# A change to a kernel

A Trainium2 kernel in raw Bass. Each change is traced through the code before it is run; then its result is given, and at the end why.

## The inputs

The reference program's inputs, by name, type and shape:

~~~text
x: float32 [6250, 128]
src: int32 [100000]
dst: int32 [100000]
edge_attr_32: float32 [100000, 32]
edge_weight: float32 [100000]
L0_gnn_W1: float32 [128, 128]
L0_gnn_b1: float32 [128]
L0_gnn_W2: float32 [128, 1]
L0_gnn_b2: float32 [1]
L0_gnn_W4: float32 [128, 128]
L0_gnn_b4: float32 [128]
L1_gnn_W0: float32 [128, 128]
L1_gnn_b0: float32 [128]
L1_gnn_W1: float32 [128, 128]
L1_gnn_b1: float32 [128]
L1_gnn_attention: float32 [2, 4, 32]
L1_gnn_scale: float32 [2, 4, 32]
L1_gnn_offset: float32 [2, 4, 32]
L2_gnn_Wq: float32 [128, 128]
L2_gnn_bq: float32 [128]
L2_gnn_Wk: float32 [128, 128]
L2_gnn_bk: float32 [128]
L2_gnn_Wv: float32 [128, 128]
L2_gnn_bv: float32 [128]
L2_gnn_We: float32 [32, 8]
L2_gnn_be: float32 [8]
L2_gnn_Wo: float32 [128, 128]
L2_gnn_bo: float32 [128]
L2_gnn_ln1_g: float32 [128]
L2_gnn_ln1_b: float32 [128]
L2_gnn_W1: float32 [128, 512]
L2_gnn_b1: float32 [512]
L2_gnn_W2: float32 [512, 128]
L2_gnn_b2: float32 [128]
L2_gnn_ln2_g: float32 [128]
L2_gnn_ln2_b: float32 [128]
L3_gnn_W1: float32 [128, 128]
L3_gnn_a_src1: float32 [4, 32]
L3_gnn_a_dst1: float32 [4, 32]
L3_gnn_b1: float32 [128]
L3_gnn_W2: float32 [128, 128]
L3_gnn_a_src2: float32 [4, 32]
L3_gnn_a_dst2: float32 [4, 32]
L3_gnn_b2: float32 [128]
~~~

## The kernel

This version passes the check below. Parts that the changes do not touch are left out, as marked.

~~~python
import concourse.bass as bass
from concourse import mybir
from contextlib import ExitStack
F32 = mybir.dt.float32
I32 = mybir.dt.int32
BF16 = mybir.dt.bfloat16
ALU = mybir.AluOpType
ACT = mybir.ActivationFunctionType
AX = mybir.AxisListType
N = 6250
E = 100000
D = 128
P = 128
CH = 784
EP = P * CH
B = 14
NG = CH // B
IT = NG // 2
# ... lines 19 to 21 left out
KG = NB // KB
# ... lines 23 to 29 left out
ROW = 132
ITEM = 138
TURN = {0: 0, 2: 1, 3: 2, 4: 3}
HEADS = [1, 4, 8, 4, 4]
HD1 = [129, 33, 17, 33, 33]
FW = [h * d for h, d in zip(HEADS, HD1)]
GW = [256, 136, 264, 136, 136]
VO = [128, 0, 128, 0, 0]
SW = [129, 136, 144, 136, 136]
ZW = [ROW, ROW, ROW, 4, 4]
GMAX, SMAX = max(GW), max(SW)
# ... lines 41 to 44 left out
class Steps:
    def __init__(self, sem, start=0):
        self.sem, self.count = sem, start
    def add(self, by=1):
        self.count += by
    def value(self):
        return self.count
def build(nc, a, out):
    with ExitStack() as ctx:
        def sb(name, shape, dt=F32):
            return ctx.enter_context(nc.sbuf_tensor(name, shape, dt))
        def sem(name):
            return ctx.enter_context(nc.semaphore(name))
# ... lines 58 to 72 left out
        dstf = sb("dstf", [P, 2, B, ROW])
        sums = sb("sums", [P, 2 * B * SMAX])
        msg = sb("msg", [P, B * max(FW)])
# ... lines 76 to 79 left out
        cont = sb("cont", [P, CH])
# ... lines 81 to 111 left out
        df = sb("df", [P, 8 * (B + 1)])
# ... lines 113 to 117 left out
        fixr = sb("fixr", [P, SMAX])
        fixm = sb("fixm", [P, 4, 8])
        fixk = sb("fixk", [P, 16])
        zrow = sb("zrow", [P, ROW])
# ... lines 122 to 130 left out
        zsts = [rows[:, o + k * KB * ROW:o + (k + 1) * KB * ROW] for k in range(ZS)]
# ... lines 132 to 135 left out
        dflat = dstf[:, :, :, :].rearrange("p s b d -> p (s b d)")
        hT = dflat[:, 0:4 * KB * P].rearrange("p (c n) -> p c n", c=4)
        sflat = small[:, :, :].rearrange("p a b -> p (a b)")
# ... lines 139 to 142 left out
        def hot(tile, at, w):
            half = B * w // 2
            return tile[:, at:at + half].bitcast(BF16).rearrange("p (b w) -> p b w", b=B)
        def hot_turned(tile, at, w):
            half = B * w // 2
            return tile[:, at:at + half].bitcast(BF16).rearrange("p (w b) -> p w b", b=B)
# ... lines 149 to 157 left out
        ex = df
# ... lines 159 to 174 left out
        lowT = msg[0:LB, 0:7 * P // 2].bitcast(BF16).rearrange("r (b c) -> r b c", b=7)
        zeros = sums[:, 0:B * ROW]
# ... lines 177 to 203 left out
        lows = [hot(msg, s * ntile // 2, P) for s in range(2)]
# ... lines 205 to 213 left out
        psA = ctx.enter_context(nc.psum_tensor("psA", [P, 4096], F32))
        psMf = psA[:, 0:2048]
        psM = psMf.rearrange("p (a b) -> p a b", b=512)
        psT = psA[:, 2048:3072]
        psX = psA[:, 3072:4096]
        msgp = psA[:, 0:B * max(FW)]
        gated = psA[:, 2 * D:(B + 2) * D]
        exq = psA[:, B * max(FW):B * max(FW) + 8 * (B + 1)]
# ... lines 222 to 227 stand in the diff
        seenf = psA[:, seen_at:seen_at + CH]
        seen = seenf.rearrange("p (w b) -> p w b", b=16)
        earlier = psA[:, seen_at + CH:seen_at + CH + P]
        nodep = psA[:, seen_at + CH + P:seen_at + CH + P + 1]
        lowg = psA[:, seen_at + CH + P + 1:seen_at + CH + P + 1 + 7 * B]
        RANKS = [(0, 10, 3072), (10, B, 3584)]
        cells = psA[:, 3968:3968 + NB]
        dcells = psM[:, 3, 0:NB]
        AR = 11
        msg_at = [j * ROW for j in range(AR)] + [1536 + j * ROW for j in range(B - AR)]
        w2p = psA[:, 2048 + B * D:2048 + B * D + D]
# ... lines 239 to 254 left out
        attr_ready = sem("attr_ready")
        sort_open = sem("sort_open")
        payload_ready = sem("payload_ready")
        held_copied = sem("held_copied")
        ones_ready = sem("ones_ready")
        keys_in = sem("keys_in")
        sorted_landed = [sem(f"sorted_landed{k}") for k in range(3)]
        sorted_used = sem("sorted_used")
# ... lines 263 to 268 stand in the diff
        zeroed = sem("zeroed")
        slim_zeroed = sem("slim_zeroed")
        zero_tile = sem("zero_tile")
        pool_const = sem("pool_const")
        consts = sem("consts")
        ends_ready = sem("ends_ready")
        endsT_ready = sem("endsT_ready")
        ends_copied = sem("ends_copied")
# ... lines 277 to 315 left out
        dve_step = sem("dve_step")
# ... lines 317 to 319 left out
        dst_landed = [sem(f"dst_landed{s}") for s in range(2)]
        dst_used = sem("dst_used")
# ... lines 322 to 326 left out
        scores_ready = sem("scores_ready")
        weights_ready = sem("weights_ready")
        sums_ready = sem("sums_ready")
        sums_saved = [sem(f"sums_saved{s}") for s in range(2)]
# ... lines 331 to 366 left out
        n_stage = sem("n_stage")
# ... lines 368 to 374 left out
        zfirst_in = sem("zfirst_in")
# ... lines 376 to 379 left out
        def grp(it):
            return bass.ds(it * KB, KB)
# ... lines 382 to 398 left out
        def _(sp):
            for q, by in ((rows_used, 2), (sums_saved[0], 16), (sums_saved[1], 16),
                          (dst_used, 2), (attr_turned, 2), (attr_copied, 1), (ebias_done, 1), (ebias_kept, 1),
# ... lines 402 to 441 left out
            wide = spread_wide.rearrange("(p c) d -> p c d", c=CH)
            for g in range(NG):
                sp.dma_start(wide[:, g * B:(g + 1) * B, :].rearrange("p b d -> p (b d)"), zeros).then_inc(zeroed, 16)
# ... lines 445 to 450 left out
            sp.dma_start(states_by_width[129][EP:EP + 1, :], sflat[0:1, 0:129]).then_inc(empty_rows, 16)
            sp.dma_start(states_by_width[144][EP:EP + 1, :], sflat[0:1, 0:144]).then_inc(empty_rows, 16)
            sp.dma_start(states_by_width[136][EP:EP + 1, :], sflat[0:1, 144:280]).then_inc(empty_rows, 16)
# ... lines 454 to 475 left out
            for ph in range(6):
                if ph < 5:
                    for g in range(KG if ph else 0):
                        sp.wait_ge(n_stage, KG * ph + g + 1)
# ... lines 480 to 482 left out
                        sp.dma_start(dst_table[ph].rearrange("(b p) w -> p b w", p=P)[:, grp(g), :],
                                     zslot(ph, g)[:, 0:KB * ZW[ph]].rearrange("p (b w) -> p b w", b=KB)).then_inc(dtab_saved, 16)
                else:
                    for g in range(KG - 1):
                        sp.wait_ge(n_stage, KG * ph + g + 1)
                        sp.dma_start(out[0:(NB - 1) * P, :].rearrange("(b p) w -> p b w", p=P)[:, grp(g), :],
                                     X[:, grp(g), :]).then_inc(outp, 16)
                    sp.wait_ge(n_stage, KG * 6)
# ... lines 491 to 504 left out
                view = spread[ph].rearrange("(p c) d -> p c d", c=CH)
# ... lines 506 to 509 left out
                if ZW[ph] == 4:
                    sp.dma_start(dflat[:, 0:CH * 4], view.rearrange("p c d -> p (c d)")).then_inc(slim_in, 16)
                if ZW[ph] == ROW:
                    for g in range(NG):
                        sp.wait_ge(dst_used, g + 1 + ph * NG)
                        sp.dma_start(dstf[:, g % 2, :, :].rearrange("p b d -> p (b d)"),
                                     view[:, g * B:(g + 1) * B, :].rearrange("p b d -> p (b d)")).then_inc(dst_landed[g % 2], 16)
# ... lines 517 to 521 left out
                if ph == 1:
                    for s in range(2):
                        sp.wait_ge(sort_out[s], 16 * B * IT)
# ... lines 525 to 536 left out
        def _(pool):
# ... lines 538 to 574 left out
            def spread_rows(ph, g):
                pool.wait_ge(n_stage, KG * ph + g + 1)
# ... lines 577 to 581 left out
            for ph in range(6):
# ... lines 583 to 587 left out
                ahead = 4 if ph == 3 else 3
# ... lines 589 to 601 left out
                pool.indirect_dma_start(zrow[:, 0:ZW[ph]], None, dst_table[ph][:, :],
                                        bass.IndirectOffsetOnAxis(ap=fixi[:, 0:1], axis=0)).then_inc(zfirst_in, 16)
# ... lines 604 to 616 left out
                else:
                    pool.wait_ge(tab_saved, 16 * KG * (TURN[ph] + 1))
                    for it in range(IT):
                        for s in range(2):
                            g = it * 2 + s
                            pool.wait_ge(idx_staged, g + (1 + TURN[ph] * (NG + 2)))
                            pool.wait_ge(rows_used, g + (1 + TURN[ph] * NG))
# ... lines 624 to 629 left out
                    for s in range(2):
                        pool.wait_ge(sums_saved[s], 16 + 16 * IT * (TURN[ph] + 1))
# ... lines 632 to 636 left out
                pool.indirect_dma_start(states[ph][:, :], bass.IndirectOffsetOnAxis(ap=fixi[:, k:k + 1], axis=0),
                                        fixr[:, 0:SW[ph]], None).then_inc(fix_out, 16)
                pool.wait_ge(fix_out, 16 * (ph + 1))
        @block.tensor
        def _(pe):
# ... lines 642 to 655 left out
            pe.matmul(dcells, ident[:, :], zrow[:, 0:NB], start=False, stop=True, skip_group_check=True).then_inc(dhist_done, 1)
# ... lines 657 to 716 left out
            for ph in range(5):
                def turn_x(tile, ready, count):
# ... lines 719 to 721 left out
                    pe.wait_ge(n_xT, xt.value())
                def project(k):
                    if k >= 3:
                        pe.wait_ge(n_stage, KG * ph + k - 2)
# ... lines 726 to 731 left out
                def table_rows(k):
# ... lines 733 to 735 left out
                    if k:
                        pe.wait_ge(n_stage, KG * ph + k)
# ... lines 738 to 741 left out
                if ph == 3:
                    pe.wait_ge(bias3f_ready, 1)
                    project(0)
                    for k in range(KG):
                        turn_x(x1s[k % 2], x1_ready, k + 1)
                        for i in range(8):
                            if i >= 2:
                                gel.add()
                                pe.wait_ge(n_gelu, gel.value())
# ... lines 751 to 759 left out
                        pe.wait_ge(n_gelu, gel.value())
# ... lines 761 to 767 left out
                for g in range(KG if ph != 3 else 0):
                    free = KG * ph + g
                    if ph == 1:
                        if g:
                            pe.wait_ge(n_evict, g)
                        else:
                            pe.wait_ge(bias3_ready, 1)
                            pe.wait_ge(n_stage, KG)
                        for b in range(KB):
                            pe.matmul(mm256[:, b, :], onesb[:, :], bias3[:, :], start=b % 2 == 0, stop=False, skip_group_check=True)
                    if ph:
                        x.add()
                        pe.wait_ge(n_x, x.value())
                    turn(KB, lambda b: t1[:, b, 0:D] if ph else X[:, g * KB + b, :]).then_inc(n_t, 1)
                    xt.add()
                    pe.wait_ge(n_xT, xt.value())
                    w = 256 if ph < 3 else 136
                    if free and ph != 1:
                        pe.wait_ge(n_stage, free)
# ... lines 787 to 797 left out
                if ph == 1:
# ... lines 799 to 803 left out
                    for it in range(IT):
                        for s in range(2):
                            g = it * 2 + s
                            pe.wait_ge(attr_landed[s], it * 48 + 48)
# ... lines 808 to 819 left out
                H, F, d1 = HEADS[ph], FW[ph], HD1[ph]
                last = sums[:, (B + B - 1) * SW[ph]:2 * B * SW[ph]]
                pe.wait_ge(sums_ready, NG * (ph + 1))
                if ph == 0:
                    pe.matmul(psX[:, 0:F], chains[0][:, :], last[:, 0:F], start=True, stop=True).then_inc(st_carry, 1)
# ... lines 825 to 840 left out
        def _(act):
# ... lines 842 to 854 left out
            def save_first_tables(g):
                act.wait_ge(n_stage, g + 1)
                act.dma_start(table[0].rearrange("(b p) w -> p b w", p=P)[:, grp(g), :],
                              stage[:, 0:KB * GW[0]].rearrange("p (b w) -> p b w", b=KB)).then_inc(tab_saved, 16)
                act.dma_start(dst_table[0].rearrange("(b p) w -> p b w", p=P)[:, grp(g), :],
                              zslot(0, g)[:, 0:KB * ZW[0]].rearrange("p (b w) -> p b w", b=KB)).then_inc(dtab_saved, 16)
            act.wait_ge(endsT_ready, 1)
            act.activation(endT, psX[0:NB, 128:128 + P], ACT.Copy).then_inc(ends_copied, 1)
            def low_digits():
                act.wait_ge(lowT_done, 1)
                act.activation(lowT[:, 0:4, :].rearrange("r b c -> r (b c)"), psT[0:LB, 0:512], ACT.Copy)
                act.activation(lowT[:, 4:7, :].rearrange("r b c -> r (b c)"), psT[0:LB, 512:7 * P], ACT.Copy).then_inc(lowT_copied, 1)
            def source_ends():
                act.wait_ge(ends1_T, 1)
                act.wait_ge(ends_saved, 16)
                act.activation(endT, psT[0:NB, 0:P], ACT.Copy).then_inc(ends1_copied, 1)
            def payloads():
# ... lines 872 to 874 left out
                for g in range(NG):
                    s, ce = g % 2, slice(g * B, (g + 1) * B)
                    act.wait_ge(dst_used, 2 + NG + g + 1)
# ... lines 878 to 881 left out
                    act.activation(payload[:, s, :, ROW:ROW + 4], heldS[:, :, D:ROW], ACT.Copy).then_inc(held_copied, 1)
                    act.activation(payload[:, s, :, ITEM - 2], ew[:, ce], ACT.Copy)
                    act.activation(payload[:, s, :, ITEM - 1], src[:, ce], ACT.Copy).then_inc(payload_ready, 1)
            def sorted_pass():
                n = 4 * (B + 1)
                def exponentials(g):
                    act.wait_ge(scores_ready, NG + g + 1)
                    act.activation(exqs[g % 2], df[:, 0:n], ACT.Exp).then_inc(weights_ready, 1)
                def scale_tail(g):
                    act.wait_ge(weighed, g + 1)
                    for j in range(AR, B):
                        for h in range(4):
                            w = h * (B + 1) + j + 1
                            m = act.activation(psA[:, msg_at[j] + 33 * h:msg_at[j] + 33 * (h + 1)], srows[g % 3][:, j + 1, 33 * h:33 * (h + 1)],
                                               ACT.Copy, scale=exqs[g % 2][:, w:w + 1])
                    m.then_inc(tail_scaled, 1)
                exponentials(0)
                for g in range(NG):
                    scale_tail(g)
                    act.wait_ge(attr_turned, g + 3)
                    act.activation(attrT[:, 0:3 * P], psT[:, 0:3 * P], ACT.Copy)
                    act.activation(attrT[0:64, 3 * P:4 * P], psT[0:64, 3 * P:4 * P], ACT.Copy).then_inc(attr_copied, 1)
# ... lines 904 to 909 left out
            t = Steps(n_t)
            aq = Steps(n_act)
            ff = Steps(n_ff)
            for ph in range(6):
                def turned(how=ACT.Copy):
                    t.add()
                    act.wait_ge(n_t, t.value())
                    act.activation(xT[:, 0:512], psT[:, 0:512], how)
                    act.activation(xT[:, 512:KB * P], psT[:, 512:KB * P], how).then_inc(n_xT, 1)
                def exponentials(g):
                    act.wait_ge(exp_asked, KG * (ph - 4) + g + 1)
                    act.activation(small[:, 4 - 2 * (g % 2), 0:56], small[:, 3 - 3 * (g % 2), 0:56], ACT.Exp).then_inc(exp_done, 1)
                def call(o_ap, i_ap, f, **kw):
                    aq.add()
                    act.wait_ge(n_act, aq.value())
# ... lines 925 to 944 left out
                def evict(g):
                    act.wait_ge(n_mm, KG + g + 1)
                    z3 = zslot(1, g)[:, 0:KB * ROW].rearrange("p (b w) -> p b w", b=KB)
# ... lines 948 to 953 left out
                    act.activation(msg[:, 0:KB * D].rearrange("p (b d) -> p b d", d=D), mm256[:, :, 0:D], ACT.Relu).then_inc(n_evict, 1)
                def normed(g):
# ... lines 956 to 958 left out
                    m.then_inc(n_stage, 1)
                def features(g):
# ... lines 961 to 967 left out
                    if ph == 4:
# ... lines 969 to 971 left out
                        act.wait_ge(n_stage, KG * ph + g + 1)
                        act.activation(aux[:, grp(g), 0:D], mm256[:, :, 0:D], ACT.Copy).then_inc(own_kept, 1)
# ... lines 974 to 981 left out
                    if ph in (1, 2):
                        act.activation(X[:, grp(g), :], t1[:, :, 0:D], ACT.Copy).then_inc(n_kept, 1)
                def keep(g):
                    turned()
                    act.activation(X[:, grp(g), :], yq, ACT.Copy).then_inc(n_kept, 1)
                if ph == 3:
                    turned()
                    inner(0)
                    for k in range(KG):
                        turned()
                        for i in range(8):
# ... lines 993 to 995 left out
                            act.wait_ge(n_ff, ff.value())
# ... lines 997 to 1023 left out
                if ph == 5:
                    normed(KG - 1)
                    continue
                H, d1, F, W = HEADS[ph], HD1[ph], FW[ph], SW[ph]
                if ph == 1:
                    payloads()
                    sorted_pass()
                else:
                    act.wait_ge(rows_used, 2 + TURN[ph] * NG)
                    for s in range(2):
                        act.activation(idx[:, s, :], src[:, s * B:(s + 1) * B], ACT.Copy).then_inc(idx_staged, 1)
# ... lines 1035 to 1047 stand in the diff
                            act.wait_ge(weights_ready, g + 1)
                            for j in range(B):
                                at = (s * B + j) * GW[0] + D
                                m = act.activation(gated[:, j * D:(j + 1) * D], rows[:, at:at + D], ACT.Copy, scale=wt[:, s, j:j + 1])
                                if j in MSG_PARTS[:-1]:
                                    m.then_inc(msg_ready, 1)
# ... lines 1054 to 1060 stand in the diff
                            m = act.activation(S3[:, :, F:F + H].rearrange("p b h -> p h b"), mx3[:, :, 1:B + 1], ACT.Copy)
                            if g < NG - 1:
                                act.activation(sc3[:, :, 0], mx3[:, :, B], ACT.Copy)
                                m = act.activation(nf3[:, :, 1:B + 1], cont[:, (g + 1) * B:(g + 2) * B].unsqueeze(1).to_broadcast([P, H, B]),
                                                   ACT.Copy, scale=BIG, bias=-BIG)
                            m.then_inc(next_ready, 1)
                        act.wait_ge(rows_used, g + (3 + TURN[ph] * NG))
                        act.activation(idx[:, s, :], src[:, bass.ds((g + 2) * B, B)], ACT.Copy).then_inc(idx_staged, 1)
                        act.wait_ge(sums_ready, g + (1 + ph * NG))
                        if ph >= 3:
# ... lines 1071 to 1077 stand in the diff
                                      sums[:, s * B * W:(s + 1) * B * W]).then_inc(sums_saved[s], 16)
                if ph == 0:
                    source_ends()
                    continue
                act.wait_ge(st_diff, ph)
                act.activation(dflat[:, 1024:1024 + H * P], dflat[:, 1024:1024 + H * P], ACT.Exp).then_inc(st_exp, 1)
                act.wait_ge(st_turn, ph)
                for k in range(H // 4):
                    m = act.activation(dflat[:, 2048 + k * 512:2048 + (k + 1) * 512], psM[:, 2 + k, :], ACT.Copy)
                m.then_inc(st_copy, 1)
                act.wait_ge(fix_pair, ph)
                act.activation(fixm[:, 2:4, 0:H], fixm[:, 0:2, 0:H], ACT.Exp).then_inc(fix_exp, 1)
        @block.vector
        def _(dve):
            st = Steps(dve_step)
            def link(ins):
                ins.then_inc(dve_step, 1)
                st.add()
                dve.wait_ge(dve_step, st.value())
            def note(ins):
                ins.then_inc(dve_step, 1)
                st.add()
            def tell(ins, steps):
                ins.then_inc(steps.sem, 1)
                steps.add()
                dve.wait_ge(steps.sem, steps.value())
            def tt(o_, a_, b_, op):
                return dve.tensor_tensor(o_, a_, b_, op)
# ... lines 1106 to 1115 left out
            link(dve.memset(zrow[:, :], 0.0))
# ... lines 1117 to 1119 left out
            link(dve.memset(sflat[:, 0:280], 0.0))
            link(dve.memset(sflat[:, 136:144], -BIG))
            dve.memset(sflat[:, 276:280], -BIG).then_inc(consts, 1)
# ... lines 1123 to 1127 left out
            link(dve.tensor_copy(numbers, colf[:, :].unsqueeze(2).to_broadcast([P, P, B])))
# ... lines 1129 to 1134 left out
            for g in range(NG):
                s, ce = g % 2, slice(g * B, (g + 1) * B)
                dve.wait_ge(dhist_used, g + 1)
                tt(dhotL[s], dlowb[:, ce].unsqueeze(1).to_broadcast([P, P, B]), numbers, ALU.is_equal)
                tt(dhotH[s], dhighb[:, ce].unsqueeze(1).to_broadcast([P, NB, B]), numbers[:, 0:NB, :], ALU.is_equal).then_inc(dhist_ready, 1)
# ... lines 1140 to 1165 left out
            def first_edges():
# ... lines 1167 to 1171 left out
                link(tt(cont[:, 1:CH], dstF[:, 1:CH], dstF[:, 0:CH - 1], ALU.is_equal))
# ... lines 1173 to 1178 left out
            def fold_weights():
                for p, (ks, kd) in ((3, ("L3_gnn_a_src1", "L3_gnn_a_dst1")), (4, ("L3_gnn_a_src2", "L3_gnn_a_dst2"))):
                    for k, name in enumerate((ks, kd)):
                        link(tt(fixr[:, 0:D], WA[p][:, 0:D], bias[:, bb(name), :], ALU.mult))
                        link(red(WA[p][:, D + 4 * k:D + 4 * k + 4], fixr[:, 0:D].rearrange("p (h d) -> p h d", h=4)))
            def mark_sources(g):
                ce = slice(g * B, (g + 1) * B)
                tt(hotS, lowb[:, ce].unsqueeze(1).to_broadcast([P, P, B]), numbers, ALU.is_equal)
                tt(hotSH, highb[:, ce].unsqueeze(1).to_broadcast([P, NB, B]), numbers[:, 0:NB, :], ALU.is_equal).then_inc(hist_ready, 1)
# ... lines 1188 to 1228 left out
            def hold_row(holds, g, j):
                if j:
                    dve.wait_ge(hold_step, holds.value())
                elif g:
                    dve.wait_ge(held_copied, g)
                    dve.wait_ge(dst_landed[g % 2], 16 + 16 * IT + 16 * (g // 2))
# ... lines 1235 to 1241 left out
                else:
                    m.then_inc(dst_used, 1)
            def build(g):
# ... lines 1245 to 1251 left out
                dve.wait_ge(dve_step, st.value())
                link(tt(same[s], lows[s], lowg[:, g % 7 * B:(g % 7 + 1) * B].unsqueeze(2).to_broadcast([P, B, P]), ALU.is_equal))
                tt(same[s], same[s], earlier.unsqueeze(1).to_broadcast([P, B, P]), ALU.mult).then_inc(built, 1)
                dve.wait_ge(built, g + 3)
            def place_edges(holds, g):
# ... lines 1257 to 1273 left out
                dve.wait_ge(dve_step, st.value())
# ... lines 1275 to 1277 left out
                dve.wait_ge(dve_step, st.value())
# ... lines 1279 to 1285 left out
            def sort_edges():
                holds = Steps(hold_step, (B - 1) * NG)
                dve.memset(payload[:, :, :, 0:ROW].rearrange("p s b (h d) -> p (s b) h d", d=33)[:, :, :, 32:33], 1.0).then_inc(ones_ready, 1)
# ... lines 1289 to 1296 left out
                dve.wait_ge(zfirst_in, 32)
                dve.wait_ge(dst_landed[0], 16 + 16 * IT)
                for j in range(B):
                    hold_row(holds, 0, j)
                dve.wait_ge(dst_used, 2 + NG + 1)
                for g in range(NG):
                    place_edges(holds, g)
                    dve.wait_ge(dst_used, 2 + NG + min(g + 2, NG))
# ... lines 1305 to 1308 left out
            for g in range(M0):
# ... lines 1310 to 1313 left out
                tt(dhotH[s], highb[:, ce].unsqueeze(1).to_broadcast([P, NB, B]), numbers[:, 0:NB, :], ALU.is_equal).then_inc(hist_ready, 1)
# ... lines 1315 to 1334 left out
            def h4(ap, h):
                return ap.rearrange("p b (h d) -> p b h d", h=h)
            def sm(k, h):
                return small[:, k, 0:KB * h].rearrange("p (b h) -> p b h", h=h)
            def ask(ins):
# ... lines 1340 to 1342 left out
                dve.wait_ge(n_actd, ad.value())
# ... lines 1344 to 1357 left out
            def take_spread():
                ad.add()
                dve.wait_ge(n_actd, ad.value())
# ... lines 1361 to 1376 left out
            def sorted_pass():
                H, d1, F, W = 4, 33, ROW, 136
# ... lines 1379 to 1382 left out
                def hb(ap):
                    return ap[:, 0:n].rearrange("p (h b) -> p h b", h=H)
# ... lines 1385 to 1387 left out
                def fronted():
                    dve.wait_ge(front_step, fs.value())
# ... lines 1390 to 1410 left out
                def below_max(g):
                    fronted()
                    tt(df[:, 0:n], sc[:, 0:n], mx[:, 0:n], ALU.subtract).then_inc(scores_ready, 1)
                def keep_max(g):
                    S3 = ssums[g % 3].rearrange("p (b w) -> p b w", w=W)
# ... lines 1416 to 1418 left out
                def weigh(g):
                    e3x = hb(exqs[g % 2])[:, :, 1:B + 1]
                    dve.wait_ge(weights_ready, NG + g + 1)
                    tt(e3x, e3x, srows[g % 3][:, 1:B + 1, ITEM - 2].unsqueeze(1).to_broadcast([P, H, B]), ALU.mult).then_inc(weighed, 1)
                def messages(g):
                    eq = hb(exqs[g % 2])
                    Sp = ssums[(g - 1) % 3][:, (B - 1) * W:B * W]
# ... lines 1426 to 1428 left out
                    tt(msgp[:, 0:AR * F].rearrange("p (b h d) -> p b h d", b=AR, h=H), h4(srows[g % 3][:, 1:AR + 1, 0:F], H),
                       eq[:, :, 1:AR + 1].rearrange("p h b -> p b h").unsqueeze(3).to_broadcast([P, AR, H, d1]), ALU.mult).then_inc(sorted_used, 1)
# ... lines 1431 to 1434 left out
                def add_row(g, j):
                    S3 = ssums[g % 3].rearrange("p (b w) -> p b w", w=W)
                    if j:
                        dve.wait_ge(acc_step, accs.value())
# ... lines 1439 to 1447 left out
                def edge_bias(g):
                    dve.wait_ge(ebias_done, g + 2)
                    tt(e3[:, :, g * B:(g + 1) * B], psX[:, 0:8 * B].rearrange("p (b h) -> p h b", h=8),
                       beb[:, :].unsqueeze(2).to_broadcast([P, 8, B]), ALU.add).then_inc(ebias_kept, 1)
# ... lines 1452 to 1509 left out
            for ph in range(6):
# ... lines 1511 to 1519 left out
                if ph > 0:
                    H, d1, F = HEADS[ph - 1], HD1[ph - 1], FW[ph - 1]
# ... lines 1522 to 1529 left out
                def inner(g):
                    x1 = x1s[g % 2]
                    mm.add()
                    dve.wait_ge(n_mm, mm.value())
                    tell(tt(x1, mmO, X[:, grp(g), :], ALU.add), pr)
                    spread_of(x1)
                def outer_first(g):
                    dve.wait_ge(x1_ready, g + 1)
                    dve.wait_ge(n_kept, kp.value())
                    link(tt(yq, x1s[g % 2], bcol("L2_gnn_ln1_g"), ALU.mult))
                    ff2.add()
                    dve.wait_ge(n_ff2, ff2.value())
# ... lines 1542 to 1558 left out
                def features(g, first=False):
                    Xg = X[:, grp(g), :]
                    Ag = aux[:, grp(g), 0:D]
                    if not first and ph < 5:
                        dve.wait_ge(n_t, tn.value())
                    if ph in (1, 2) and not first or ph in (2, 4) and first:
                        dve.wait_ge(n_kept, kp.value())
# ... lines 1566 to 1570 left out
                    if ph == 1:
                        link(tt(f1, Xg, R[:, :, D:D + 1].to_broadcast([P, KB, D]), ALU.mult))
                        tell(tt(f1, f1, R[:, :, 0:D], ALU.subtract), usd)
                        link(tt(f1, f1, Ag, ALU.add))
                        centre(f1)
                    if ph == 2:
                        Rh = h4(R[:, :, 0:F], 4)
                        link(ts(sm(2, 4), Rh[:, :, :, 32], 1e-10, ALU.max))
                        link(dve.reciprocal(sm(2, 4), sm(2, 4)))
                        tell(tt(h4(f1, 4), Rh[:, :, :, 0:32], sm(2, 4).unsqueeze(3).to_broadcast([P, KB, 4, 32]), ALU.mult), usd)
# ... lines 1581 to 1585 left out
                    if ph in (4, 5):
                        Rh = h4(R[:, :, 0:F], 4)
# ... lines 1588 to 1596 left out
                        link(tt(pair, pair, small[:, 6, 0:28].unsqueeze(1).to_broadcast([P, 2, 28]), ALU.mult))
                        if ph == 5 and g >= 2:
                            dve.wait_ge(n_stage, KG * 5 + g - 1)
                        tell(tt(h4(mix, 4), Rh[:, :, :, 0:32], e1.unsqueeze(3).to_broadcast([P, KB, 4, 32]), ALU.mult), usd)
                        if ph == 5 and g:
                            take_spread()
                        link(tt(h4(f2, 4), h4(Ag, 4), e2.unsqueeze(3).to_broadcast([P, KB, 4, 32]), ALU.mult))
                        link(tt(mix, mix, f2, ALU.add))
                        if ph == 4:
                            tell(tt(mix, mix, bcol("L3_gnn_b1"), ALU.add), x)
# ... lines 1607 to 1613 left out
                def tables(g):
                    Ag = aux[:, grp(g), 0:D]
                    mm.add()
                    dve.wait_ge(n_evict, g + 1) if ph == 1 else dve.wait_ge(n_mm, mm.value())
                    if g and ph != 1:
                        dve.wait_ge(tab_saved, 16 * (KG * TURN[ph] + g))
                    z3 = zslot(ph, g)[:, 0:KB * ZW[ph]].rearrange("p (b w) -> p b w", b=KB)
# ... lines 1621 to 1628 left out
                    if ph == 0:
# ... lines 1630 to 1633 left out
                        tell(tt(z3[:, :, 0:D], m1, bcol("L0_gnn_b1"), ALU.add), stg)
                        link(tt(Ag, Ag, indeg[:, grp(g)].unsqueeze(2).to_broadcast([P, KB, D]), ALU.mult))
                        link(tt(Ag, Ag, X[:, grp(g), :], ALU.add))
                    if ph == 1:
                        link(tt(f2, z3[:, :, 0:D], bcol("att"), ALU.mult))
                        link(red(sm(2, 4), h4(f2, 4)))
                        tell(stt(z3[:, :, D:ROW], sm(2, 4), 0.2, sm(2, 4), ALU.mult, ALU.max), stg)
                        norm(f3, f2, 4, f3)
                        link(tt(f3, f3, bcol("scale1"), ALU.mult))
                        tell(tt(Ag, f3, bcol("offset1"), ALU.add), opn)
                    if ph == 2:
                        link(tt(st4[:, :, 0:D], m1, bcol("L2_gnn_bq"), ALU.add))
                        link(tt(h4(st4[:, :, D:GW[2]], 8)[:, :, :, 0:16], h4(mmX, 8), h4(bcol("L2_gnn_bv"), 8), ALU.add))
                        spread_free()
                        tell(tt(z3[:, :, 0:D], m2, bcol("L2_gnn_bk"), ALU.add), stg)
                    if ph in (3, 4):
                        link(cp(h4(st4[:, :, 0:132], 4)[:, :, :, 0:32], h4(m1, 4)))
# ... lines 1651 to 1656 left out
                        tell(stt(aux[:, grp(g), D:D + 4], sm(2, 4), 0.2, sm(2, 4), ALU.mult, ALU.max), stg)
# ... lines 1658 to 1689 left out
                if ph == 5:
                    take_spread()
                    continue
                if ph == 0:
                    first_edges()
                    dve.memset(cont[:, 0:1], 0.0).then_inc(chains_ready, 1)
# ... lines 1696 to 1709 left out
                H, d1, F, W, V = HEADS[ph], HD1[ph], FW[ph], SW[ph], VO[ph]
                n = H * (B + 1)
                def hb(ap):
                    return ap[:, 0:n].rearrange("p (h b) -> p h b", h=H)
                if ZW[ph] == 4:
                    dve.wait_ge(slim_in, 16 * (ph - 2))
                    dve.wait_ge(zfirst_in, 16 * (ph + 1))
                    z = dflat[:, 0:CH * 4].rearrange("p (c h) -> p c h", h=4)
                    link(cp(z[:, 0, :], zrow[:, 0:4]))
                    for h in range(4):
                        link(dve.tensor_tensor_scan(ebuf[:, h * CH:(h + 1) * CH], cont[:, :], z[:, :, h], 0.0, ALU.mult, ALU.add))
                e3 = ebuf[:, :].rearrange("p (h c) -> p h c", c=CH)
                if ph != 1:
                    for s in range(2):
                        dve.wait_ge(sums_saved[s], 16 + 16 * IT * TURN[ph])
                    link(dve.memset(sums[:, (2 * B - 1) * W:2 * B * W], 0.0))
# ... lines 1726 to 1732 stand in the diff
                su = Steps(sums_ready, NG * ph)
                ru = Steps(rows_used, 2 + NG * TURN.get(ph, 0))
                sr = Steps(scores_ready, NG * ph)
# ... lines 1736 to 1741 stand in the diff
                    return cont[:, g * B:(g + 1) * B]
                def hold(g, j, first=False):
                    s = g % 2
                    prev = held[:, j - 1, :] if j else held[:, B - 1, :]
                    if j:
                        dve.wait_ge(hold_step, holds.value())
                    if first and j == 0:
                        m = cp(held[:, 0, :], zrow[:, 0:D])
                    else:
                        m = stt(held[:, j, :], prev, same_chain(g)[:, j:j + 1], dstf[:, s, j, 0:D], ALU.mult, ALU.add)
                    if j < B - 1:
                        m.then_inc(hold_step, 1)
                        holds.add()
                    else:
                        m.then_inc(dst_used, 1)
                        du.add()
                def turned_messages(g, G3, Sp):
                    eq = hb(chain_exq)
# ... lines 1760 to 1772 stand in the diff
                        ahead = not (last and s)
                        G3 = rows[:, s * B * GW[ph]:(s + 1) * B * GW[ph]].rearrange("p (b w) -> p b w", b=B)
                        S3 = sums[:, s * B * W:(s + 1) * B * W].rearrange("p (b w) -> p b w", b=B)
                        Sp = sums[:, ((2 - s) * B - 1) * W:(2 - s) * B * W]
                        ce = bass.ds(g * B, B)
                        dve.wait_ge(rows_landed[s], it * (16 * B) + (16 * B + TURN[ph] * IT * 16 * B))
                        if ph == 0:
                            G1 = G3[:, :, 0:D]
                            link(tt(G1, held, G1, ALU.subtract))
                            link(stt(G1, G1, 0.0, w2p.unsqueeze(1).to_broadcast([P, B, D]), ALU.max, ALU.mult))
                            if g >= M0:
                                mark_sources(g)
                            tell(red(ex[:, s * B:(s + 1) * B], G1), sr)
                            dve.wait_ge(gate_ready, g + 1)
                            link(ts(wt[:, s, :], ex[:, s * B:(s + 1) * B], 1.0, ALU.add))
                            tell(dve.reciprocal(wt[:, s, :], wt[:, s, :]), wr)
                            dve.wait_ge(sums_saved[s], it * 16 + 16)
                            note(dve.tensor_tensor_scan(S3[:, :, D], same_chain(g), wt[:, s, :], Sp[:, D:D + 1], ALU.mult, ALU.add))
# ... lines 1791 to 1797 stand in the diff
                                link(tt(s3, G3[:, :, 132:136].rearrange("p b h -> p h b"), e3[:, 0:4, ce], ALU.add))
                                link(stt(s3, s3, 0.2, s3, ALU.mult, ALU.max))
                            if g:
                                dve.wait_ge(next_ready, g + (TURN[ph] - 1) * NG)
                            link(dve.tensor_tensor_scan(fm[:, 0:n], nf[:, 0:n], sc[:, 0:n], 0.0, ALU.add, ALU.max))
                            link(dve.tensor_tensor_scan(mx[:, 0:n][:, ::-1], nf[:, 1:n + 1][:, ::-1], fm[:, 0:n][:, ::-1], 0.0, ALU.add, ALU.max))
                            tell(tt(df[:, 0:n], sc[:, 0:n], mx[:, 0:n], ALU.subtract), sr)
# ... lines 1805 to 1818 stand in the diff
                        for j in range(B):
                            if ph == 0 and j in [0] + [k + 1 for k in MSG_PARTS[:-1]]:
                                if j <= MSG_PARTS[-2]:
                                    parts.add()
                                    dve.wait_ge(msg_ready, parts.value())
                                else:
                                    dve.wait_ge(rows_used, g + 3)
                            if j:
                                dve.wait_ge(acc_step, accs.value())
                                prev = S3[:, j - 1, 0:A]
                            else:
                                prev = fixr[:, 0:A] if ph else Sp[:, 0:A]
                            m = stt(S3[:, j, 0:A], prev, same_chain(g)[:, j:j + 1], part[:, j * A:(j + 1) * A], ALU.mult, ALU.add)
# ... lines 1832 to 1834 left out
                            else:
                                m.then_inc(sums_ready, 1)
                                su.add()
                            if wide and ahead:
                                if ph == 0 and j == 0:
                                    dve.wait_ge(hist_used, g + 1)
                                hold(g + 1, j)
                        dve.wait_ge(sums_ready, su.value())
                        if wide and ahead:
                            dve.wait_ge(dst_used, du.value())
                wr = Steps(weights_ready)
                if ph != 1:
# ... lines 1847 to 1853 stand in the diff
                            hold(0, j, first=True)
                        dve.wait_ge(dst_used, du.value())
                    for it in range(IT):
                        turn(it, it == IT - 1)
                if ph == 0:
                    dve.wait_ge(first_end, 16)
                    link(tt(chunkf[:, 1:2], firstk[:, 0:1], chunkf[:, 0:1], ALU.min))
                    dve.tensor_scalar(fixi[:, 1:2], chunkf[:, 1:2], -1.0, None, ALU.add).then_inc(fix1_ready, 1)
                    dve.wait_ge(fix1_ready, 1)
                last = sums[:, (2 * B - 1) * W:2 * B * W]
                if ph == 0:
                    dve.wait_ge(st_carry, 1)
                    dve.wait_ge(fix_in, 16)
                    dve.tensor_tensor(fixr[:, 0:F], fixr[:, 0:F], psX[:, 0:F], ALU.add).then_inc(fix_ready, 1)
# ... lines 1868 to 1875 stand in the diff
                dg = dflat[:, 0:H * P].rearrange("p (h c) -> p h c", h=H)
                vv = dflat[:, 1024:1024 + H * P].rearrange("p (h c) -> p h c", h=H)
                dve.tensor_tensor(dg, ident[:, :].unsqueeze(1).to_broadcast(three), last[:, F:F + H].unsqueeze(2).to_broadcast(three),
                                  ALU.mult).then_inc(st_diag, 1)
                dve.wait_ge(st_max, ph)
                link(tt(vv, psMf[:, 0:H * P].rearrange("p (h c) -> p h c", h=H), fars[int(ph == 1)][:, :].unsqueeze(1).to_broadcast(three), ALU.add))
                link(red(fixk[:, 0:H], vv, ALU.max))
                dve.tensor_tensor(vv, vv, fixk[:, 0:H].unsqueeze(2).to_broadcast(three), ALU.subtract).then_inc(st_diff, 1)
                dve.wait_ge(fix_in, 16 * (ph + 1))
                link(tt(fixk[:, 8:8 + H], fixk[:, 0:H], fixr[:, F:F + H], ALU.max))
                link(tt(fixm[:, 0, 0:H], fixr[:, F:F + H], fixk[:, 8:8 + H], ALU.subtract))
# ... lines 1887 to 1891 left out
                link(tt(hd(msg[:, 0:F]), hd(psX[:, 0:F]), fixm[:, 3, 0:H].unsqueeze(2).to_broadcast([P, H, d1]), ALU.mult))
                link(tt(hd(fixr[:, 0:F]), hd(fixr[:, 0:F]), fixm[:, 2, 0:H].unsqueeze(2).to_broadcast([P, H, d1]), ALU.mult))
                link(tt(fixr[:, 0:F], fixr[:, 0:F], msg[:, 0:F], ALU.add))
                dve.tensor_copy(fixr[:, F:F + H], fixk[:, 8:8 + H]).then_inc(fix_ready, 1)
# ... lines 1896 to 1927 left out
~~~

## The check

Each version is built for the chip and then run in the instruction-level simulator with its race detector on. The run must end, and the outputs must be finite and agree with the reference within bounds. A version can fail by a data race, a semaphore race, a deadlock, NaN or inf, wrong values, a read of memory that it has not written, or a refusal by the build. The simulator fills memory that was never written with NaN and refuses most reads of bytes that still belong to an earlier tile.

## Change 1, to the kernel above

~~~diff
--- before.py
+++ after.py
@@ -222,6 +222,11 @@
         chain_msg = psA[:, 0:(B + 1) * 132]
         chain_gate = rows[:, 5120:5120 + (B + 1) * 132]
         chain_exq = psA[:, 2048:2048 + 4 * (B + 1)]
+        wide_msg = psA[:, 0:(B + 1) * 136]
+        wide_held = psA[:, 2048:2048 + (B + 1) * D]
+        wide_exq = sflat[:, 0:8 * (B + 1)]
+        acc_gate = msg[:, 0:(B + 1) * 34].bitcast(BF16)
+        hold_gate = msg[:, (B + 1) * 34:(B + 1) * 66].bitcast(BF16)
         held = psA[:, 2048:2048 + B * D].rearrange("p (b d) -> p b d", d=D)
         heldS = psA[:, 0:B * ROW].rearrange("p (b d) -> p b d", d=ROW)
         seen_at = 2048
@@ -263,6 +268,10 @@
         pass_saved = [sem(f"pass_saved{k}") for k in range(3)]
         front_step = sem("front_step")
         gates_ready = sem("gates_ready")
+        turned2 = sem("turned2")
+        mixed2 = sem("mixed2")
+        wide_gates = sem("wide_gates")
+        carried2 = sem("carried2")
         states_turned = sem("states_turned")
         weighed = sem("weighed")
         tail_scaled = sem("tail_scaled")
@@ -1035,13 +1044,35 @@
                 def chain_gates(g):
                     act.activation(chain_gate.rearrange("p (f b) -> p f b", b=B + 1)[:, :, 1:B + 1],
                                    cont[:, g * B:(g + 1) * B].unsqueeze(1).to_broadcast([P, F, B]), ACT.Copy).then_inc(gates_ready, 1)
+                def wide_gates_of(gate, feats, g):
+                    return act.activation(gate.rearrange("p (f b) -> p f b", b=B + 1)[:, :, 1:B + 1],
+                                          cont[:, g * B:(g + 1) * B].unsqueeze(1).to_broadcast([P, feats, B]), ACT.Copy)
+                def turn_held(g):
+                    view = wide_held.rearrange("p (f b) -> p f b", b=B + 1)
+                    act.wait_ge(dst_landed[g % 2], 16 + 32 * IT + 16 * (g // 2))
+                    if g:
+                        act.wait_ge(mixed2, g)
+                        act.activation(view[:, :, 0], view[:, :, B], ACT.Copy).then_inc(carried2, 1)
+                        act.wait_ge(carried2, g)
+                        act.activation(view[:, :, 1:B + 1].rearrange("p f b -> p b f"), dstf[:, g % 2, :, 0:D], ACT.Copy)
+                    else:
+                        act.wait_ge(zfirst_in, 48)
+                        act.activation(view[:, :, 0:2], zrow[:, 0:D].unsqueeze(2).to_broadcast([P, D, 2]), ACT.Copy)
+                        act.activation(view[:, :, 2:B + 1].rearrange("p f b -> p b f"), dstf[:, 0, 1:B, 0:D], ACT.Copy)
+                    wide_gates_of(hold_gate, 64, g).then_inc(turned2, 1)
                 if ph >= 3:
                     act.wait_ge(n_stage, KG * (ph + 1))
                     act.wait_ge(n_kept, 3 * KG)
                     chain_gates(0)
+                if ph == 2:
+                    act.wait_ge(n_stage, KG * 3)
+                    turn_held(0)
+                    wide_gates_of(acc_gate, 68, 0).then_inc(wide_gates, 1)
                 for it in range(IT if ph != 1 else 0):
                     for s in range(2):
                         g = it * 2 + s
+                        if ph == 2 and g < NG - 1:
+                            turn_held(g + 1)
                         act.wait_ge(scores_ready, g + (1 + ph * NG))
                         if ph == 0:
                             act.activation(ex[:, s * B:(s + 1) * B], ex[:, s * B:(s + 1) * B], ACT.Exp, scale=-1.0, bias=b2b[:, 0:1]).then_inc(gate_ready, 1)
@@ -1054,7 +1085,7 @@
                             m.then_inc(rows_used, 1)
                         else:
                             n = H * (B + 1)
-                            act.activation((chain_exq if ph >= 3 else exq)[:, 0:n], df[:, 0:n], ACT.Exp).then_inc(weights_ready, 1)
+                            act.activation((chain_exq if ph >= 3 else wide_exq)[:, 0:n], df[:, 0:n], ACT.Exp).then_inc(weights_ready, 1)
                             act.wait_ge(sums_saved[s], it * 16 + (16 + 16 * IT * TURN[ph]))
                             mx3, sc3, nf3 = (t[:, 0:n].rearrange("p (h b) -> p h b", h=H) for t in (mx, sc, nf))
                             S3 = sums[:, s * B * W:(s + 1) * B * W].rearrange("p (b w) -> p b w", b=B)
@@ -1071,7 +1102,12 @@
                             act.activation(S3[:, :, 0:F], chain_msg.rearrange("p (f b) -> p b f", b=B + 1)[:, 1:B + 1, :], ACT.Copy).then_inc(states_turned, 1)
                             if g < NG - 1:
                                 chain_gates(g + 1)
-                            act.wait_ge(states_turned, g + 1 + (ph - 3) * NG)
+                            act.wait_ge(states_turned, g + 1 + (ph - 2) * NG)
+                        if ph == 2:
+                            act.activation(S3[:, :, 0:F], wide_msg.rearrange("p (f b) -> p b f", b=B + 1)[:, 1:B + 1, :], ACT.Copy).then_inc(states_turned, 1)
+                            if g < NG - 1:
+                                wide_gates_of(acc_gate, 68, g + 1).then_inc(wide_gates, 1)
+                            act.wait_ge(states_turned, g + 1)
                         if ph:
                             act.wait_ge(next_ready, g + 1 + TURN[ph] * NG - NG)
                         act.dma_start(states[ph][0:EP, :].rearrange("(p c) w -> p c w", c=CH)[:, bass.ds(g * B, B), :].rearrange("p b w -> p (b w)"),
@@ -1726,7 +1762,10 @@
                     if ph >= 3:
                         dve.wait_ge(n_kept, kp.value())
                         link(dve.memset(chain_gate.rearrange("p (f b) -> p f b", b=B + 1)[:, :, 0], 0.0))
-                    link(dve.memset(held[:, B - 1, :], 0.0)) if ZW[ph] == ROW else None
+                    if ph == 2:
+                        for gate in (acc_gate, hold_gate):
+                            link(dve.memset(gate.rearrange("p (f b) -> p f b", b=B + 1)[:, :, 0], 0.0))
+                    link(dve.memset(held[:, B - 1, :], 0.0)) if ph == 0 else None
                     link(cp(w2p, bias[:, bb("L0_gnn_W2"), :])) if ph == 0 else None
                     link(dve.memset(mx[:, :], 0.0))
                 du = Steps(dst_used, 2 + NG * ph)
@@ -1736,6 +1775,7 @@
                 holds = Steps(hold_step, (B - 1) * NG * ph)
                 accs = Steps(acc_step, (B - 1) * NG * ph)
                 parts = Steps(msg_ready)
+                mxd = Steps(mixed2)
                 wide = int(ZW[ph] == ROW)
                 part, A = (msgp, F) if ph else (gated, D)
                 def same_chain(g):
@@ -1760,13 +1800,33 @@
                     by_feature = chain_msg.rearrange("p (h d b) -> p h d b", h=H, b=B + 1)
                     dve.wait_ge(weights_ready, g + (1 + NG * ph))
                     if g:
-                        dve.wait_ge(states_turned, g + (ph - 3) * NG)
+                        dve.wait_ge(states_turned, g + (ph - 2) * NG)
                     note(tt(by_feature[:, :, :, 0], Sp[:, 0:F].rearrange("p (h d) -> p h d", h=H), eq[:, :, 0].unsqueeze(2).to_broadcast([P, H, d1]), ALU.mult))
                     dve.wait_ge(gates_ready, g + 1 + (ph - 3) * NG)
                     tell(tt(by_feature[:, :, :, 1:B + 1].rearrange("p h d b -> p b h d"), h4(G3[:, :, 0:F], H),
                             eq[:, :, 1:B + 1].rearrange("p h b -> p b h").unsqueeze(3).to_broadcast([P, B, H, d1]), ALU.mult), ru)
                     dve.wait_ge(dve_step, st.value())
                     tell(dve.tensor_tensor_scan(chain_msg, chain_gate, chain_msg, 0.0, ALU.mult, ALU.add), su)
+                def hold_turn(g):
+                    dve.wait_ge(turned2, g + 1)
+                    dve.tensor_tensor_scan(wide_held[:, 0:64 * (B + 1)], hold_gate, wide_held[:, 0:64 * (B + 1)], 0.0, ALU.mult, ALU.add)
+                    dve.tensor_tensor_scan(wide_held[:, 64 * (B + 1):D * (B + 1)], hold_gate, wide_held[:, 64 * (B + 1):D * (B + 1)],
+                                           0.0, ALU.mult, ALU.add).then_inc(dst_used, 1)
+                    du.add()
+                def wide_messages(g, G3, Sp):
+                    eq = hb(wide_exq)
+                    by_feature = wide_msg.rearrange("p (h d b) -> p h d b", h=H, b=B + 1)
+                    dve.wait_ge(weights_ready, g + (1 + NG * ph))
+                    if g:
+                        dve.wait_ge(states_turned, g)
+                    note(tt(by_feature[:, :, :, 0], Sp[:, 0:F].rearrange("p (h d) -> p h d", h=H), eq[:, :, 0].unsqueeze(2).to_broadcast([P, H, d1]), ALU.mult))
+                    tell(tt(by_feature[:, :, :, 1:B + 1].rearrange("p h d b -> p b h d"), h4(G3[:, :, V:V + F], H),
+                            eq[:, :, 1:B + 1].rearrange("p h b -> p b h").unsqueeze(3).to_broadcast([P, B, H, d1]), ALU.mult), ru)
+                    dve.wait_ge(dve_step, st.value())
+                    dve.wait_ge(wide_gates, g + 1)
+                    half = 68 * (B + 1)
+                    dve.tensor_tensor_scan(wide_msg[:, 0:half], acc_gate, wide_msg[:, 0:half], 0.0, ALU.mult, ALU.add)
+                    tell(dve.tensor_tensor_scan(wide_msg[:, half:2 * half], acc_gate, wide_msg[:, half:2 * half], 0.0, ALU.mult, ALU.add), su)
                 def turn(it, last):
                     for s in range(2):
                         g = it * 2 + s
@@ -1791,7 +1851,9 @@
                         else:
                             s3 = hb(sc)[:, :, 1:B + 1]
                             if ph == 2:
-                                link(tt(G3[:, :, 0:D], G3[:, :, 0:D], held, ALU.mult))
+                                dve.wait_ge(dst_used, du.value())
+                                tell(tt(G3[:, :, 0:D], G3[:, :, 0:D],
+                                        wide_held.rearrange("p (f b) -> p b f", b=B + 1)[:, 1:B + 1, :], ALU.mult), mxd)
                                 link(red(s3.rearrange("p h b -> p b h"), h4(G3[:, :, 0:D], 8)))
                                 link(stt(s3, s3, 0.25, e3[:, :, ce], ALU.mult, ALU.add))
                             if ph >= 3:
@@ -1805,14 +1867,10 @@
                             if ph >= 3:
                                 turned_messages(g, G3, Sp)
                                 continue
-                            dve.wait_ge(sums_saved[s], it * 16 + (16 + 16 * IT * TURN[ph]))
-                            dve.wait_ge(weights_ready, g + (1 + NG * ph))
-                            e3x = hb(exq)[:, :, 1:B + 1]
-                            note(tt(fixr[:, 0:F].rearrange("p (h d) -> p h d", h=H), Sp[:, 0:F].rearrange("p (h d) -> p h d", h=H),
-                                    hb(exq)[:, :, 0].unsqueeze(2).to_broadcast([P, H, d1]), ALU.mult))
-                            tell(tt(msgp[:, 0:B * F].rearrange("p (b h d) -> p b h d", b=B, h=H), h4(G3[:, :, V:V + F], H),
-                                    e3x.rearrange("p h b -> p b h").unsqueeze(3).to_broadcast([P, B, H, d1]), ALU.mult), ru)
-                            dve.wait_ge(dve_step, st.value())
+                            if ahead:
+                                hold_turn(g + 1)
+                            wide_messages(g, G3, Sp)
+                            continue
                         if wide and ahead:
                             nxt = (it + s) * 16 + (16 + 16 * IT * ph)
                             dve.wait_ge(dst_landed[1 - s], nxt)
@@ -1847,7 +1905,9 @@
                     if ph:
                         link(cp(hb(sc)[:, :, 0], hb(mx)[:, :, B]))
                         link(ts(hb(nf)[:, :, 1:B + 1], same_chain(0).unsqueeze(1).to_broadcast([P, H, B]), -1.0, ALU.add, BIG, ALU.mult))
-                    if wide:
+                    if ph == 2:
+                        hold_turn(0)
+                    if ph == 0:
                         dve.wait_ge(dst_landed[0], 16 + 16 * IT * ph)
                         dve.wait_ge(zfirst_in, 16 * (ph + 1))
                         for j in range(B):
@@ -1868,8 +1928,7 @@
                     dve.wait_ge(fix_ready, 1)
                     source_bases()
                     continue
-                if ph >= 3:
-                    dve.wait_ge(states_turned, (ph - 2) * NG)
+                dve.wait_ge(states_turned, (ph - 1) * NG) if ph > 1 else None
                 if ph > 1:
                     dve.wait_ge(next_ready, TURN[ph] * NG)
                 three = [P, H, P]
~~~

### Trace

1. The hunks in order.
 - New views: `wide_msg` psA 0:2040, `wide_held` psA 2048:3968, `wide_exq` sflat 0:120, and `acc_gate` and `hold_gate` as BF16 views of `msg`.
 - Semaphores `turned2`, `mixed2`, `wide_gates`, `carried2`.
 - ACT: `wide_gates_of` and `turn_held`, a phase 2 prologue, and `turn_held(g + 1)` per trip.
 - ACT exponent output moves from `exq` to `wide_exq` in phase 2.
 - ACT: `states_turned` offset becomes `(ph - 2) * NG`, with a phase 2 copy of `wide_msg` into `S3`.
 - DVE setup: memsets of gate column 0, and the `held` memset for phase 0 only.
 - DVE: `mxd`, `hold_turn` and `wide_messages` are new, and the `states_turned` offset changes.
 - DVE phase 2: the product with `held` becomes a product with a view of `wide_held`.
 - DVE: the old message block and its waits are removed, `hold_turn(0)` is the start, and the end wait becomes `(ph - 1) * NG`.

2. Sizes with B = 14. `wide_msg` is 15*136 = 2040 columns, ending before bank 4 at 2048. `wide_held` is 15*128 = 1920, so 2048 to 3968, where `cells` begins. `acc_gate` is 510 fp32 = 1020 bf16 = 68*15. `hold_gate` is msg 510:990, 480 fp32 = 960 bf16 = 64*15. `msg` has 14*136 = 1904 columns. Each half scan has matching counts: 960 against 960, and 1020 against 1020. The old `exq` at 1904 would fall inside `wide_msg`, and the move to `wide_exq` avoids this.

3. Are the scan operands legal? Each reads a bf16 gate in SBUF and fp32 data in PSUM, and writes fp32 to PSUM. The Trainium skill's page "PSUM — Partial Sum Buffer" allows a VectorE instruction one PSUM tensor input and asks for 4-byte writes there. Both hold.

4. Counts at g = 0. ACT waits `dst_landed[0]` at 16 + 32*28, which is phase 2's first landing on that slot, and `zfirst_in` 48 = 16*3. It writes columns 0 and 1 from `zrow`, columns 2 to 14 from `dstf` rows 1 to 13, and gate columns 1 to 14, then gives `turned2` 1. All 15 columns of all 128 features are written. DVE `hold_turn(0)` waits for 1, scans both halves and raises `dst_used` to 2 + 2*56 + 1 = 115. The transfer for g = 2 waits `g + 1 + ph * NG` = 115, so the slot is released only after ACT has read it.

5. Does `turn_held(1)` overwrite live data? It waits `mixed2` 1, raised by the product of g = 0, which itself waits `dst_used` 115. The carry copy raises `carried2` to 1 and ACT waits for 1 before the new columns. At g = 28 the numbers are `mixed2` 28 and `carried2` 28. At g = 55 they are 55, and no `turn_held(56)` is issued. DVE calls `hold_turn(g + 1)` for the same trips through `ahead`. This closes.

6. Bank conflicts. Between the product of g and `turned2` g + 2, DVE's printed work is on SBUF operands, while ACT is in banks 4 to 7. During `hold_turn`, ACT's next work is the exponent, `df` to `wide_exq`, both SBUF. DVE fills banks 0 to 3 before `sums_ready`, ACT reads them after it, and DVE's next write waits `states_turned` g. The order is closed by those waits.

7. Removed waits. In its phase 2 trips DVE no longer waits `sums_saved`, but it no longer writes `S3` there. ACT writes it after its own `sums_saved` wait. `Sp` at g is covered by `states_turned` g, and at g = 0 by the linked memset. `states_turned` ends phase 2 at 56, so phase 3's g = 0 value is 57, matching `g + 1 + (ph - 2) * NG`. The end wait is 56 in phase 2 and 112 in phase 3.

8. Do the operands of the product have one shape? The line is `tell(tt(G3[:, :, 0:D], G3[:, :, 0:D], wide_held.rearrange("p (f b) -> p f b", b=B + 1)[:, 1:B + 1, :], ALU.mult), mxd)`. `G3` is `"p (b w) -> p b w"` with b = 14, so output and first input are [128, 14, 128]. The second input is rearranged to [128, 128, 15], with dim 1 the feature and dim 2 the edge column. The slice `1:B + 1` acts on dim 1, giving features 1 to 14, and the full last dim gives 15 columns: [128, 14, 15].

9. Could the order of names still give the intended shape? In `chain_msg.rearrange("p (f b) -> p b f", b=B+1)[:, 1:B + 1, :]` the edge axis is dim 1, and the slice gives [128, 14, feature]. ACT's new `wide_msg` copy also uses `p b f`. In `turn_held` the `p f b` view is sliced as `[:, :, 1:B + 1]`, then turned. Only the product mixes the `p f b` order with a slice on dim 1.

10. Consequence. Per partition the output and first input name 14*128 = 1792 elements, and the second input names 14*15 = 210. The last dims are 128 and 15, and no broadcast is requested. `tt` passes the operands straight to `dve.tensor_tensor`. An elementwise instruction cannot pair these patterns. The call is reached while phase 2 is being traced at g = 0, before anything runs. The Trainium skill does not say which check names it. If a builder let it through, the values would be wrong, as features 1 to 14 would stand for edges.

11. Remaining places. `hold_step` and `acc_step` lose their phase 2 increments, and the printed phases 3 and 4 do not use them. Lines 1658 to 1689 and the other users of `msg` at the start of phase 2 are left out, so nothing is claimed there.

12. Weighing. The semaphore counts, banks and gate sizes close on the printed lines. The product's operands are [128, 14, 128] and [128, 14, 15] on every schedule, at construction time, which precedes any run-time fault. The forecast is a refusal by the build over mismatched operand shapes, with wrong values as the lesser alternative.

Verdict before the run: the build refuses it (chance of passing: 3 in 100).

### Result

The version passed the check. It also gave the right result on a Trainium2 chip.

## Why change 1 passed

A near version failed with a data race:

~~~text
PsumBankConflict: PSUM bank conflict (core 0): DVE READ(psA) and the earlier Activation WRITE(psA) both use PSUM bank 7, partitions 0-31, and nothing orders them: the earlier instruction is Activation instruction #2307 and engine DVE is only synchronized with Activation instructions through #2306.
Prior Instruction I-25115 : ACT Activation wait:S[scores_ready]>=113 out=[dt.float32@psA_set+3968:[[4096, 128], [1, 120]]] in=[dt.float32@df_set:[[120, 128], [1, 120]], 0, 1, 0] func=ActivationFunctionType.Exp  update:S[weights_ready]++1
[cut]
~~~

From that version to this one:

~~~diff
--- before.py
+++ after.py
@@ -225,5 +225,5 @@
         wide_msg = psA[:, 0:(B + 1) * 136]
         wide_held = psA[:, 2048:2048 + (B + 1) * D]
-        wide_exq = psA[:, 2048 + (B + 1) * D:2048 + (B + 1) * D + 8 * (B + 1)]
+        wide_exq = sflat[:, 0:8 * (B + 1)]
         acc_gate = msg[:, 0:(B + 1) * 34].bitcast(BF16)
         hold_gate = msg[:, (B + 1) * 34:(B + 1) * 66].bitcast(BF16)
~~~

The easiest place to break is the overlap of two engines between `turn_held(g + 1)` and `wide_messages(g, ...)`. In trip g = 0 of phase 2, ACT issues `turn_held(1)`, then waits for `scores_ready` at 0 + 1 + 2*56 = 113 and runs the `Exp`. DVE, after its scores, calls `hold_turn(g + 1)`, which waits only for `turned2` 2. It waits for `weights_ready` later, in `wide_messages`. So nothing orders the `Exp` and the two scans.

The near version put `wide_exq` at psA 2048 + 15*128 = 3968, length 120. `wide_held` ends at 3968. The addresses are disjoint, but bank 7 covers 3584 to 4095, so both use it. The message names the `Exp` (`scores_ready` 113, output at 3968) as #2307 and DVE as synchronized through #2306. The DVE read is not named; it is likely the second scan of `hold_turn(1)`, over 3008 to 3968.

`wide_exq = sflat[:, 0:8 * (B + 1)]` keeps the `Exp` out of PSUM. The rule, in the message and in the PSUM page, is that two engines need an order per bank and quadrant, not per address. The product is sound: its operand is turned to edge by feature, [128, 14, 128].

The trace in hindsight. Step 8 went wrong, and steps 9, 10 and 12 rest on it. It quoted the product's operand as `"p (f b) -> p f b"` and took a shape of [128, 14, 15]. The line turns the axes, `"p (f b) -> p b f"`, so `[:, 1:B + 1, :]` selects the 14 edge columns and leaves 128 features, matching `G3[:, :, 0:D]`. The pass and the right result on the chip agree with that and not with the quoted shape. The order `p f b` belongs to `view` in `turn_held`, which is sliced on its last dim. Reading the product line again beside its output shape would have shown this before the run; step 9 had the same pattern for `wide_msg` before it.

Step 6 did reach the real risk: it places the exponent's output in SBUF during `hold_turn`. It gave this half a sentence and did not note that no wait separates the two, so the location of `wide_exq` alone decides. The counts in steps 2, 4, 5 and 7 recount correctly.

To carry over. When scratch results of one engine are moved next to a PSUM region that another engine scans, compare banks rather than columns, and find the wait that orders the two. Copy a rearrange string exactly before deriving a shape mismatch from it.
